# A change to a kernel

A Trainium2 kernel in raw Bass. Each change is traced through the code before it is run; then its result is given, and at the end why.

## The inputs

From the reference program:

~~~python
kernel_name = 'mk_prb_d2_jaxref_r8_60b62a'
~~~

The reference program's inputs, by name, type and shape:

~~~text
L0_attn_hidden_states: float32 [8, 512, 128]
L0_attn_wq: float32 [128, 128]
L0_attn_bq: float32 [128]
L0_attn_wk: float32 [128, 128]
L0_attn_bk: float32 [128]
L0_attn_wv: float32 [128, 128]
L0_attn_bv: float32 [128]
L0_attn_wo: float32 [128, 128]
L0_attn_bo: float32 [128]
L0_ffn_w_router: float32 [128, 8]
L0_ffn_w1: float32 [8, 128, 512]
L0_ffn_b1: float32 [8, 512]
L0_ffn_w2: float32 [8, 512, 128]
L0_ffn_b2: float32 [8, 128]
L1_attn_g1: float32 [128]
L1_attn_Wq: float32 [1024, 128]
L1_attn_Wkv: float32 [128, 128]
L1_attn_Wout: float32 [128, 1024]
L1_attn_g2: float32 [128]
L1_ffn_w_gate: int32 [384, 128]
L1_ffn_w_up: int32 [384, 128]
L1_ffn_w_down: int32 [128, 384]
~~~

## The kernel

This version passes the check below. Parts that the changes do not touch are left out, as marked.

~~~python
from contextlib import ExitStack
import concourse.bass as bass
from concourse import mybir
ALU = mybir.AluOpType
ACT = mybir.ActivationFunctionType
AX = mybir.AxisListType
F32 = mybir.dt.float32
F32R = mybir.dt.float32r
BF16 = mybir.dt.bfloat16
I32 = mybir.dt.int32
U32 = mybir.dt.uint32
P = 128
B = 8
T = 512
E = 128
NT = T // P
EPS = 1e-5
NEG = -1e30
LOWEST = -3e38
H0, D0 = 16, 8
HG = 4
G = H0 // HG
ROW_KLO, ROW_QLO, ROW_MAX = 8, 16, 24
ROW_SUMLO = 4
QSCALE0 = D0 ** -0.5
BAND = [(0, 384, 0, 128), (0, 512, 0, 0), (0, 512, 1, 0), (128, 384, 1, 0)]
BAND_T = [(0, 384, 0), (0, 512, 384), (0, 512, 896), (128, 384, 1408)]
HALF0 = 896
PV_ORDER = (1, 2, 0, 3)
NE, F0 = 8, 512
FC = F0 // P
TT = B * NT
TURN_B = 4
TURNS_B = -(-(TT + NE - 1) // TURN_B)
NS = TURNS_B * TURN_B
AT_B1, AT_W2, AT_B2, EXPERT = F0, F0 + FC, 2 * F0 + FC, 2 * F0 + FC + E
INV = 8
ROUNDER = 1.5 * 2 ** 23
PAD = TT // 2
H1, D1 = 16, 64
NP = H1 // 2
QB, PB = 3, 4
QSCALE1, NORM_EPS, ROOT_SCALE = 16.0, 1e-12, 4.0
HID = 384
HC = HID // P
DEQUANT = 1.0 / 127.0
DR, AR = 3, 2
PER_N = dict(n_full=11, n_free=11, own=6, var=1, veps=1, rstd=1, xn=1, xcopied=1, halved=8, parted=8,
# ... lines 49 to 55 stand in the diff
PER_C = dict(squared=6, d_full=24, d_free=23, a_full=35, a_free=35, own=24, var=1, veps=1, rstd=1,
             sums=6, lens=6, q_n=6, h1=3, masked=24, pv=4, g_free=2, inverted=1, fin=1, stored=16)
CREDITED = dict(d_free=1, a_free=1, g_free=1, sums=1, h1=1, r_free=1, added=1, n_free=1, parted=1, q_max=1, xcopied=1, stored=1, pv=1,
                xt_free=1, y_full=1, y_free=1, staged=2, out0=1, out1=1, out2=1, out3=1)
N_POOL, N_SETUP, N_SETUP_ALL, N_FIRST, N_LATER = 23, 17, 19, 29, 10
N_LATE = 38
N_SORT = 9
class Signal:
    def __init__(self, ctx, nc, phase, name, per):
        self.name = f"{phase}_{name}"
        self.sem = ctx.enter_context(nc.semaphore(self.name))
        self.most = 0
        self.per, self.credit, self.n = per, CREDITED.get(name, 0), 0
    def add(self, k):
        self.n += k
        self.most = max(self.most, self.n)
        return k
    def restart(self):
        self.n = 0
    def at(self, b, k):
        return b * self.per + (k + self.credit)
class Ring:
    def __init__(self, full, free, slots):
        self.full, self.free, self.slots = full, free, slots
        self.number = {}
    def fillable(self, b, what):
        n = self.number.setdefault(what, len(self.number))
        return self.free.at(b, max(n - len(self.slots) + 1, 0))
    def slot(self, what):
        return self.slots[self.number[what] % len(self.slots)]
    def filled(self, b, what):
        return self.full.at(b, self.number[what] + 1)
    def before(self, b, what):
        return self.free.at(b, self.number[what])
    def emptied(self, b, what, before=0):
        return self.free.at(b, max(self.number[what] + 1 - before, 0))
def two_layers(nc, x, wq, bq, wk, bk, wv, bv, wo, bo, w_router, w1, b1, w2, b2,
               g1, wq1_t, wkv1_t, wout1_t, g2, w_gate_t, w_up_t, w_down_t, tokens_x, slots_y, out):
    x_d = x.rearrange("b (i p) e -> p b i e", p=P)
    out_d = out.rearrange("b (i p) e -> b p i e", p=P)
    with ExitStack() as ctx:
        def sb(name, shape, dt=F32):
            return ctx.enter_context(nc.sbuf_tensor(name, shape, dt))
        def sem(name):
            return ctx.enter_context(nc.semaphore(name))
        banks_d = [ctx.enter_context(nc.psum_tensor(f"ring_d{n}", [P, T], F32)) for n in range(DR)]
        gather = ctx.enter_context(nc.psum_tensor("gather", [P, T], F32))
        banks_a = [ctx.enter_context(nc.psum_tensor(f"ring_a{n}", [P, 2 * T], F32)) for n in range(AR)]
        wq_rep, wk_rep = sb("wq_rep", [P, G, HG, 4, D0]), sb("wk_rep", [P, G, HG, 4, D0])
        wv_sb, wo_sb = sb("wv_sb", [P, E]), sb("wo_sb", [P, E])
        bq_col, bk_col, bk_in = sb("bq_col", [P, G]), sb("bk_col", [P, G]), sb("bk_in", [P, G])
        bv_all, bo_all, g2_all = sb("bv_all", [P, E]), sb("bo_all", [P, E]), sb("g2_all", [P, E])
        g1_col = sb("g1_col", [P, 1])
        router_sb = sb("router_sb", [P, NE])
        wq1_sb = sb("wq1_sb", [P, H1 * D1])
        wkv1_sb = sb("wkv1_sb", [P, 2 * D1])
        wout1_sb = sb("wout1_sb", [P, NP, E])
        wffn = sb("wffn", [P, 3, HID])
        ident = sb("ident", [P, P])
        qlo_neg, klo_neg, ones_row, sumlo_neg = (sb(n, [P, 1]) for n in ("qlo_neg", "klo_neg", "ones_row", "sumlo_neg"))
        rows4 = sb("rows4", [P, 4, HG])
        masks = sb("masks", [P, 2, T], BF16)
        rev_e = sb("rev_e", [P, NT, NE])
        pick_sum = sb("pick_sum", [P, HG, 32])
        spread = sb("spread", [P, NP, P], F32R)
        x_all = sb("x_all", [P, B, NT, E])
        xn_all = sb("xn_all", [P, TT, E])
        gate_all = sb("gate_all", [P, TT, NE])
        wgt_all = sb("wgt_all", [P, TT])
        slots, slots_now = sb("slots", [P, TT], U32), sb("slots_now", [P, NT], U32)
        tokens, tokens_now = sb("tokens", [P, NS], U32), sb("tokens_now", [P, TURN_B], U32)
        xn, xn_t = sb("xn", [P, NT, E]), sb("xn_t", [P, T])
        stats, mv = sb("stats", [P, NT, 6]), sb("mv", [P, NT, 2])
        veps, rstd = sb("veps", [P, NT]), sb("rstd", [P, NT])
        exponents = sb("exponents", [P, NT + H1])
        full, hi = sb("full", [P, T]), sb("hi", [P, T], F32R)
        k_rows, q_rows = sb("k_rows", [P, G, T], F32R), sb("q_rows", [P, G, T], F32R)
        q_max = sb("q_max", [P, 2, T], F32R)
        rows = sb("rows", [P, H0, T], F32R)
        v_aug = sb("v_aug", [P, NT, H0, 32])
        dump = sb("dump", [P, 2, T], BF16)
        mx = sb("mx", [P, HG, NT])
        m_cols = sb("m_cols", [P, NT, HG, 32])
        arena = sb("arena", [P, 16384])
        o_raw, o_t = sb("o_raw", [P, T]), sb("o_t", [P, T])
        rden = sb("rden", [P, NT, HG])
        o_n, acc = sb("o_n", [P, NT, E]), sb("acc", [P, NT, E])
# ... lines 143 to 149 left out
        experts = arena[:, 0:NE * EXPERT].rearrange("p (e n) -> p e n", e=NE)
        b_at = NE * EXPERT
        staged = arena[:, b_at:b_at + TURN_B * EXPERT].rearrange("p (u n) -> p u n", u=TURN_B)
        sort_at = b_at + EXPERT
        b_at += TURN_B * EXPERT
        hidden = arena[:, b_at:b_at + 2 * F0].rearrange("p (u c t) -> p u c t", u=2, c=FC)
        at_tile = arena[:, b_at:b_at + TT * NS].rearrange("p (t s) -> p t s", t=TT)
        x_in = arena[:, b_at + 1024:b_at + 1536].rearrange("p (u e) -> p u e", u=TURN_B)
        x_t = arena[:, b_at + 1536:b_at + 1792].rearrange("p (u t) -> p u t", u=2)
        y_out = arena[:, b_at + 1792:b_at + 2304].rearrange("p (u e) -> p u e", u=TURN_B)
# ... lines 160 to 191 left out
        ones, before, steps = sort_view(P), sort_view(P), sort_view(TT)
# ... lines 193 to 211 left out
        s_x0, s_x, s_pool, s_set, s_phase = sem("first_x_in"), sem("x_in"), sem("pool_setup"), sem("dve_setup"), sem("phase_done")
        n_first, n_later, n_pool, n_set = [0], [0], [0], [0]
        def signals(phase, per):
# ... lines 215 to 219 left out
            if phase == "R":
                s["R"] = Ring(s["r_full"], s["r_free"], [banks_a[n][:, at:at + T] for n in range(AR) for at in (0, T)])
                return s
            if phase == "N":
                s["N"] = Ring(s["n_full"], s["n_free"], banks_d[2:])
                s["k_dma"] = [s["k_dma0"], s["k_dma1"], s["k_dma2"], s["k_dma3"]]
                return s
            s["D"] = Ring(s["d_full"], s["d_free"], banks_d if phase == "C" else banks_d[:2])
            if phase != "L":
                s["A"] = Ring(s["a_full"], s["a_free"], banks_a)
            return s
        SN, SL, SA = signals("N", PER_N), signals("L", PER_L), signals("A", PER_A)
        SB, SR, SC = signals("B", PER_B), signals("R", PER_R), signals("C", PER_C)
# ... lines 233 to 244 left out
        def _(pe):
            pe.wait_ge(s_pool, N_POOL)
            def mm(out, lhs, rhs, start=True, stop=True):
                return pe.matmul(out, lhs, rhs, start=start, stop=stop, skip_group_check=True)
            def turn(slot, tile_of, n=NT):
                return [pe.transpose(slot[:, i * P:(i + 1) * P], tile_of(i), ident[:]) for i in range(n)][-1]
            pe.wait_ge(s_set, N_SETUP)
            credit(pe, SA["pv"])
            def turn_x0(b):
                N = SN["N"]
                SN["n_full"].restart()
# ... lines 256 to 258 left out
            def project(b, which, g, w):
# ... lines 260 to 262 left out
                mm(N.slot((which, g))[:], w[:, g].rearrange("p h c d -> p (h c d)"), xn_t[:]).then_inc(N.full.sem, N.full.add(1))
            def project_v(b):
                N = SN["N"]
                pe.wait_ge(N.free.sem, N.fillable(b, "v"))
                [mm(N.slot("v")[:, i * P:(i + 1) * P], xn_t[:, i * P:(i + 1) * P], wv_sb[:])
                 for i in range(NT)][-1].then_inc(N.full.sem, N.full.add(1))
            def route(b):
                N = SN["N"]
                pe.wait_ge(N.free.sem, N.fillable(b, "logits"))
                [mm(N.slot("logits")[:, i * NE:(i + 1) * NE], xn_t[:, i * P:(i + 1) * P], router_sb[:])
                 for i in range(NT)][-1].then_inc(N.full.sem, N.full.add(1))
            def score_rows(s, t, b, g, i, heads):
# ... lines 275 to 279 left out
                for h in heads:
                    pe.wait_ge(D.free.sem, D.fillable(t, ("max", g, i, h)))
                    mm(D.slot(("max", g, i, h))[:, 0:many], q_rows[:, g, i * P:(i + 1) * P],
# ... lines 283 to 288 left out
            def attend(b, last):
                s = SA
                D, A = s["D"], s["A"]
                for name in ("d_full", "a_full", "pv"):
                    s[name].restart()
                def score_cols(g, h, half):
                    pe.wait_ge(A.free.sem, A.fillable(b, ("probs", HG * g + h, half)))
                    sl = A.slot(("probs", HG * g + h, half))
                    for j in (2 * half, 2 * half + 1):
                        first, many, at = BAND_T[j]
                        at += 128 if half == 0 else -HALF0
                        ins = mm(sl[:, at:at + many], rows[:, HG * g + h, j * P:(j + 1) * P],
                                 q_max[:, g % 2, first:first + many])
                    ins.then_inc(A.full.sem, A.full.add(1))
                def values(g, js):
# ... lines 304 to 307 left out
                    for j in js:
                        first, many, at = BAND_T[j]
                        for h in range(HG):
                            ins = mm(gather[32 * h:32 * h + 32, first:first + many], v_aug[:, j, HG * g + h, :],
                                     probs[:, (HG * g + h) % 8, at:at + many],
                                     start=(j == PV_ORDER[0]), stop=(j == PV_ORDER[-1]))
                    if js[-1] == PV_ORDER[-1]:
                        ins.then_inc(s["pv"].sem, s["pv"].add(1))
# ... lines 316 to 319 left out
                for g in range(G):
# ... lines 321 to 324 left out
                    for i in range(NT):
                        for heads, half in (((0, 1), 0), ((2,), 1), ((3,), None)):
# ... lines 327 to 331 left out
                            if g and i == 0 and half == 0:
                                pe.wait_ge(s["q_max"].sem, s["q_max"].at(b, g))
                            if half is not None:
                                score_cols(g, i, half)
# ... lines 336 to 357 left out
                        turn_x0(b + 1)
                values(G - 1, PV_ORDER)
                if not last:
                    project_v(b + 1)
                turn_out(G - 1)
                pe.wait_ge(D.free.sem, D.emptied(b, ("o.T", G - 1)))
                pe.wait_ge(D.free.sem, D.fillable(b, "heads.T"))
                turn(D.slot("heads.T"), lambda i: o_n[:, i, :]).then_inc(D.full.sem, D.full.add(1))
                pe.wait_ge(D.free.sem, D.emptied(b, "heads.T"))
                pe.wait_ge(D.free.sem, D.fillable(b, "attended"))
                [mm(D.slot("attended")[:, i * P:(i + 1) * P], o_t[:, i * P:(i + 1) * P], wo_sb[:])
                 for i in range(NT)][-1].then_inc(D.full.sem, D.full.add(1))
            turn_x0(0)
            for g in range(2):
                project(0, "k", g, wk_rep)
                project(0, "q", g, wq_rep)
            for i in range(NT):
                score_rows(SL, 0, 0, 0, i, range(HG))
            route(0)
            project_v(0)
            turn_max(SL, 0, 0)
            pe.wait_ge(s_later, 16 * N_LATER)
            with pe.Fori(0, B - 1) as b:
                attend(b, last=False)
            attend(B - 1, last=True)
            phase_end(pe, 1)
            s = SB
            pe.wait_ge(s_sort_const, 2)
            pe.wait_ge(s_sort, 1)
            mm(banks_d[0][:, 0:NE * TT], before, hot_e.rearrange("p e t -> p (e t)"))
            mm(banks_d[0][:, NE * TT:2 * NE * TT], ones, hot_e.rearrange("p e t -> p (e t)")).then_inc(s_rank, 1)
            for t in range(TT):
                if t % INV == 0:
                    pe.wait_ge(s_hot, t // INV + 1)
                    pe.wait_ge(s_rows, t // INV + 1)
                ins = mm(banks_d[2][:, 0:2 * NS], at_place[:, t], parts[:, t].rearrange("p a s -> p (a s)"),
# ... lines 394 to 430 stand in the diff
                s = SR
                R = s["R"]
                if behind:
                    pe.wait_ge(SC["a_free"].sem, SC["A"].emptied(b - 1, ("probs", NP - 1, 2)))
                for name, src, ready in (("xn.T", xn, s["xn"]), ("xa.T", xa, s["xa"])):
                    pe.wait_ge(ready.sem, ready.at(b, 1))
                    pe.wait_ge(R.free.sem, R.fillable(b, name))
                    turn(R.slot(name), lambda i: src[:, i, :]).then_inc(R.full.sem, R.full.add(1))
            def project_kv(b):
                R = SR["R"]
                pe.wait_ge(R.free.sem, R.emptied(b, "xa.T"))
                pe.wait_ge(R.free.sem, R.fillable(b, "k|v"))
                sl = R.slot("k|v")
                [mm(sl[:, i * P:(i + 1) * P], xa_t[:, i * P:(i + 1) * P], wkv1_sb[:])
                 for i in range(NT)][-1].then_inc(R.full.sem, R.full.add(1))
            def q_of(n, slot):
                return [mm(slot[:, i * P:(i + 1) * P], xa_t[:, i * P:(i + 1) * P], wq1_sb[:, n * P:(n + 1) * P])
                        for i in range(NT)][-1]
            def first_q(b):
                R = SR["R"]
                for n in range(2):
                    pe.wait_ge(R.free.sem, R.fillable(b, ("q", n)))
                    q_of(n, R.slot(("q", n))).then_inc(R.full.sem, R.full.add(1))
            def turn_k(b):
                s = SR
                R = s["R"]
                pe.wait_ge(s["k_n"].sem, s["k_n"].at(b, 1))
                for a in range(2):
                    pe.wait_ge(R.free.sem, R.fillable(b, ("k.T", a)))
                    turn(R.slot(("k.T", a)),
                         lambda i: k_nat[:, a, i].rearrange("p r d -> p (r d)").bitcast(F32)).then_inc(R.full.sem, R.full.add(1))
            def attend(b, last):
                s = SC
                D, A = s["D"], s["A"]
                for name in ("d_full", "a_full", "pv"):
                    s[name].restart()
                if not last:
                    SR["r_full"].restart()
# ... lines 469 to 471 left out
                def gate_up(c):
                    pe.wait_ge(A.free.sem, A.fillable(b, ("gu", c)))
                    sl = A.slot(("gu", c))
                    [mm(sl[:, n * T:(n + 1) * T], wffn[:, n, c * P:(c + 1) * P], xn_t[:])
                     for n in range(2)][-1].then_inc(A.full.sem, A.full.add(1))
                def turn_q(n):
# ... lines 478 to 483 left out
                    [pe.transpose(sl[:, c * T + i * P:c * T + (i + 1) * P],
                                  q_nat[:, n % 2, 2 * i + c].rearrange("p a d -> p (a d)").bitcast(F32), ident[:])
                     for c in range(2) for i in range(NT)][-1].then_inc(A.full.sem, A.full.add(1))
                def stacked(out, j, q):
                    mm(out, k_stack[:, 0, j * P:(j + 1) * P], q, stop=False)
                    return mm(out, k_stack[:, 1, j * P:(j + 1) * P], q, start=False)
# ... lines 490 to 504 left out
                def values1(n):
# ... lines 506 to 508 left out
                    [mm(sl[D1 * c:D1 * c + D1, j * P:T], v1[:, j, :], p_of(n, c, j), start=(j == 0), stop=(j == NT - 1))
                     for j in range(NT) for c in range(2)][-1].then_inc(D.full.sem, D.full.add(1))
                def sums1(m):
                    if m == 0:
                        pe.wait_ge(s["g_free"].sem, s["g_free"].at(b, 0))
                    for j in range(NT):
                        for h in range(HG):
                            ins = mm(gather[32 * h:32 * h + 32, j * P:T], pick_sum[:, m, :], p_of(2 * m + h // 2, h % 2, j),
                                     start=(m == 0 and j == 0), stop=(m == NP // 2 - 1 and j == NT - 1))
                    ins.then_inc(s["pv"].sem, s["pv"].add(1))
# ... lines 519 to 541 left out
                [mm(sl[:, i * P:(i + 1) * P], h1[:, c, i * P:(i + 1) * P],
# ... lines 543 to 547 left out
                def spread_sums(n):
                    pe.wait_ge(D.free.sem, D.fillable(b, ("1/sum", n)))
                    mm(D.slot(("1/sum", n))[:], spread[:, n, :], rsum_rows).then_inc(D.full.sem, D.full.add(1))
# ... lines 551 to 554 left out
                for n in range(NP):
# ... lines 556 to 558 left out
                    ins = [mm(gather[:, i * P:(i + 1) * P], o1[:, n, i * P:(i + 1) * P], wout1_sb[:, n, :],
                              start=(n == 0 and i == 0), stop=(n == NP - 1)) for i in range(NT)][-1]
                    if n == NP - 1:
                        ins.then_inc(D.full.sem, D.full.add(1))
# ... lines 563 to 569 left out
            with pe.Fori(0, B - 1) as b:
# ... lines 571 to 573 left out
        def _(sp):
# ... lines 575 to 590 left out
            first(bv_all[:], bv.rearrange("(a e) -> a e", a=1).to_broadcast([P, E]))
            sp.wait_ge(s_set, 5)
            def pad_k(b, g):
                s = SN
                s["k_dma"][g].restart()
# ... lines 596 to 604 left out
            for t, v in ((bo_all, bo), (g2_all, g2)):
                later(t[:], v.rearrange("(a e) -> a e", a=1).to_broadcast([P, E]))
# ... lines 607 to 613 left out
            with sp.Fori(0, B - 1) as b:
# ... lines 615 to 622 left out
            for dst, src in ((experts[:, :, 0:F0], w1.rearrange("e d f -> d e f")),
                             (experts[:, :, AT_B1:AT_W2], b1.rearrange("e (f c) -> f e c", c=FC)),
                             (experts[:, :, AT_W2:AT_B2], w2.rearrange("e (f c) d -> f e (c d)", c=FC)),
                             (experts[:, :, AT_B2:EXPERT], b2.rearrange("(a e) d -> a e d", a=1).to_broadcast([P, NE, E]))):
# ... lines 627 to 629 left out
            y_rows = slots_y.rearrange("(b u p) e -> u p b e", u=TURN_B, p=P)
            with sp.Fori(1, TURNS_B) as b:
                for u in range(TURN_B):
                    sp.wait_ge(s["y_free"].sem, s["y_free"].at(b, u - 3))
                    sp.dma_start(y_rows[u][:, bass.ds(b - 1, 1)].rearrange("p o e -> p (o e)"), y_out[:, u]).then_inc(s["out"][u].sem, s["out"][u].add(16))
            for u in range(TURN_B):
                sp.wait_ge(s["y_free"].sem, s["y_free"].at(TURNS_B - 1, u + 1))
                sp.dma_start(y_rows[u, :, TURNS_B - 1], y_out[:, u]).then_inc(s["out"][u].sem, 16)
# ... lines 638 to 640 left out
            with sp.Fori(0, B) as b:
                sp.wait_ge(s["fin"].sem, s["fin"].at(b, 1))
                sp.dma_start(out_d[bass.ds(b, 1)].rearrange("o p i e -> (o p) i e"), fin).then_inc(s["stored"].sem, s["stored"].add(16))
            sp.wait_ge(s["stored"].sem, 16 * B + 1)
        @block.gpsimd
        def _(pool):
            def step(ins):
                ins.then_inc(s_pool, 1)
# ... lines 649 to 660 left out
            step(pool.memset(ident[:], 0.0))
            keep(ident[:], ALU.not_equal, 1.0, 0, [[-1, P]], 1)
# ... lines 663 to 677 left out
            def x_root(b):
                for name in ("veps", "rstd", "xcopied"):
                    SN[name].restart()
                root(SN, 1, b)
            def keep_x(b):
                s = SN
                pool.wait_ge(s["xn"].sem, s["xn"].at(b, 1))
                pool.tensor_copy(xn_all[:, bass.ds(b * NT, NT), :], xn[:]).then_inc(s["xcopied"].sem, s["xcopied"].add(1))
            def attend(b, last):
                s = SA
                s["masked"].restart()
                for h in range(H0):
                    for half in range(2):
                        pool.wait_ge(s["A"].free.sem, s["A"].emptied(b, ("probs", h, half)))
                        apart(pool)
                        at = 256 if half == 0 else HALF0
                        v = arena[:, (h % 8) * 2 * HALF0 + at:(h % 8) * 2 * HALF0 + at + 1024] \
                            .rearrange("p (j t) -> p j t", j=2)[:, :, 0:P]
                        pool.affine_select(
                            out=v, in_=v, compare_op=ALU.is_ge, fill=0.0, base=0,
                            pattern=[[0, 2], [-1 if half == 0 else 1, P]], channel_multiplier=1 if half == 0 else -1).then_inc(s["masked"].sem, s["masked"].add(1))
# ... lines 699 to 705 left out
            def late(ins):
                ins.then_inc(s_late, 1)
# ... lines 708 to 716 left out
            with pool.Fori(0, B - 1) as b:
# ... lines 718 to 721 left out
            for ins in (
# ... lines 723 to 737 left out
                ins().then_inc(s_sort_const, 1)
# ... lines 739 to 752 left out
            def fetch_inputs(u):
                pool.indirect_dma_start(x_in[:, u, :], None, tokens_x, bass.IndirectOffsetOnAxis(
# ... lines 755 to 757 left out
            fetch_tokens(tokens[:, 0:TURN_B])
            pool.wait_ge(SB["turn"].sem, SB["turn"].at(0, 1))
            for u in range(TURN_B):
                fetch_inputs(u)
            SB["turn"].restart()
            with pool.Fori(1, TURNS_B) as b:
                for u in range(TURN_B):
                    pool.wait_ge(SB["in"][u].sem, SB["in"][u].at(b, 0))
                apart(pool)
                fetch_tokens(tokens[:, bass.ds(b * TURN_B, TURN_B)])
                for u in range(TURN_B):
                    pool.wait_ge(SB["turn"].sem, SB["turn"].at(b, 1))
                    pool.wait_ge(SB["xt_full"].sem, SB["xt_full"].at(b, u - 3))
                    apart(pool)
                    fetch_inputs(u)
            for u in range(TURN_B):
                SB["in"][u].add(16)
            for u in range(TURN_B):
                pool.wait_ge(SB["out"][u].sem, SB["out"][u].at(TURNS_B, 0))
            phase_end(pool, 2)
            def fetch_slots(b):
                s = SR
                s["picked"].restart()
                s["back"].restart()
                pool.wait_ge(s["added"].sem, s["added"].at(b, 0))
                apart(pool)
                pool.tensor_copy(slots_now[:], slots[:, bass.ds(b * NT, NT)]).then_inc(s["picked"].sem, s["picked"].add(1))
            def fetch(b, tiles_of):
# ... lines 786 to 788 left out
                for i in tiles_of:
                    pool.indirect_dma_start(y_back[:, i, :], None, slots_y, bass.IndirectOffsetOnAxis(
# ... lines 791 to 799 left out
            def attend(b, last):
                s = SC
                for name in ("veps", "rstd", "lens", "masked"):
                    s[name].restart()
                for name in () if last else ("veps", "rstd", "lens"):
                    SR[name].restart()
                for n in range(NP):
# ... lines 807 to 809 left out
                    for third, spans in enumerate((((0, 512),), ((896, 512),), ((1792, 256), (2304, 128)))):
                        pool.wait_ge(s["A"].free.sem, s["A"].emptied(b, ("probs", n, third)))
                        apart(pool)
                        for lo, gap in spans:
                            v = arena[:, at + lo:at + lo + 2 * gap].rearrange("p (j t) -> p j t", j=2)[:, :, 0:P]
                            ins = pool.affine_select(out=v, in_=v, compare_op=ALU.is_ge, fill=0.0, base=0,
                                                     pattern=[[0, 2], [1, P]], channel_multiplier=-1)
                        ins.then_inc(s["masked"].sem, s["masked"].add(1))
# ... lines 818 to 835 left out
            with pool.Fori(0, B - 1) as b:
# ... lines 837 to 839 left out
        def _(act):
# ... lines 841 to 849 left out
            def x_turned0(b):
                N = SN["N"]
                SN["halved"].restart()
# ... lines 853 to 864 left out
            def expl(b):
                s = SN
                s["lge"].restart()
                act.wait_ge(s["lg"].sem, s["lg"].at(b, 1))
                act.activation(lge[:], lg[:], ACT.Exp).then_inc(s["lge"].sem, s["lge"].add(1))
            def attend(b, last):
                s = SA
                A = s["A"]
                s["a_free"].restart()
                s["g_free"].restart()
                def out_rows(g):
# ... lines 876 to 878 left out
                    act.activation(o_raw[:], gather[:], ACT.Copy).then_inc(s["g_free"].sem, s["g_free"].add(1))
                for g in range(G):
                    ahead = g + 2 < G or not last
                    b_ahead = b + (g + 2) // G
                    for i in range(HG):
                        h = HG * g + i
                        for half in range(2):
                            act.wait_ge(A.full.sem, A.filled(b, ("probs", h, half)))
                            sl = A.slot(("probs", h, half))
                            if half == 0:
                                act.wait_ge(s["pv"].sem, s["pv"].at(b, max(g - 1, 0)))
                            act.activation(probs[:, h % 8, half * HALF0:(half + 1) * HALF0],
                                           sl[:, 128:1024] if half == 0 else sl[:, 0:HALF0], ACT.Exp).then_inc(A.free.sem, A.free.add(1))
                        if i == 0 and ahead:
                            halve(b_ahead, "k", (g + 2) % G, bk_col, 1.0)
                        if g > 1 and i == 0:
                            out_rows(g - 2)
                        if g + 1 == G and i == 2:
                            out_rows(g - 1)
                        if i == 2 and ahead:
                            halve(b_ahead, "q", (g + 2) % G, bq_col, QSCALE0)
                    if g == 1 and not last:
                        x_turned0(b + 1)
                if not last:
                    expl(b + 1)
                out_rows(G - 1)
            x_turned0(0)
            for g in range(2):
                halve(0, "k", g, bk_col, 1.0)
                halve(0, "q", g, bq_col, QSCALE0)
            expl(0)
            with act.Fori(0, B - 1) as b:
                attend(b, last=False)
            attend(B - 1, last=True)
            phase_end(act, 1)
            s = SB
            for t in range(0, TT, INV):
                act.wait_ge(s_tiled, t // INV + 1)
# ... lines 917 to 925 stand in the diff
            phase_end(act, 2)
            credit(act, SC["a_free"])
            def move_x(b):
                s = SR
                s["moved"].restart()
                act.wait_ge(s["r_full"].sem, s["R"].filled(b, "xn.T"))
                act.activation(xn_t[:], s["R"].slot("xn.T"), ACT.Copy).then_inc(s["moved"].sem, s["moved"].add(1))
            def move_kv(b):
                s = SR
                act.wait_ge(s["r_full"].sem, s["R"].filled(b, "k|v"))
                kv = tiles(s["R"].slot("k|v"))
                act.activation(v1, kv[:, :, D1:2 * D1], ACT.Copy)
                act.activation(kf, kv[:, :, 0:D1], ACT.Copy)
                act.activation(kn, kv[:, :, 0:D1], ACT.Square).then_inc(s["moved"].sem, s["moved"].add(1))
            def move_k(b):
                s = SR
                for a in range(2):
                    act.wait_ge(s["r_full"].sem, s["R"].filled(b, ("k.T", a)))
                    act.activation(k_stack[:, a, :], s["R"].slot(("k.T", a)), ACT.Copy).then_inc(s["moved"].sem, s["moved"].add(1))
            def first_squares(b):
                s = SR
                s["squared"].restart()
                for n in range(2):
                    act.wait_ge(s["r_full"].sem, s["R"].filled(b, ("q", n)))
                    if n:
                        act.wait_ge(s["sums"].sem, s["sums"].at(b, 2))
                    act.activation(q_sq.rearrange("p g d -> p (g d)"), s["R"].slot(("q", n)),
                                   ACT.Square).then_inc(s["squared"].sem, s["squared"].add(1))
            def attend(b, last):
                s = SC
                D, A = s["D"], s["A"]
                s["a_free"].restart()
                s["squared"].restart()
                def squares(n):
                    act.wait_ge(D.full.sem, D.filled(b, ("q", n)))
                    if n == 2:
                        act.wait_ge(SR["sums"].sem, SR["sums"].at(b, 3))
# ... lines 963 to 1002 left out
            with act.Fori(0, B - 1) as b:
# ... lines 1004 to 1006 left out
        def _(dve):
            def setup(ins):
                ins.then_inc(s_set, 1)
# ... lines 1010 to 1014 left out
            def row_stats(s, src, b):
                for i in range(NT):
                    ins = dve.bn_stats(stats[:, i, :], src(i))
                ins.then_inc(s["own"].sem, s["own"].add(1))
                dve.wait_ge(s["own"].sem, s["own"].at(b, s["own"].n))
                apart(dve)
                for i in range(NT):
                    ins = dve.bn_aggr(mv[:, i, :], stats[:, i, :])
                ins.then_inc(s["var"].sem, s["var"].add(1))
            def row_apply(s, k, src, dst, b):
                dve.wait_ge(s["rstd"].sem, s["rstd"].at(b, k))
                dve.wait_ge(s["var"].sem, s["var"].at(b, k))
                for i in range(NT):
                    ins = dve.tensor_scalar(dst[:, i, :], src(i), mv[:, i, 0:1], rstd[:, i:i + 1], ALU.subtract, ALU.mult)
                return ins
            credit(dve, SA["d_free"], SL["d_free"], SN["parted"])
            def x_of(b):
                return x_all[:, bass.ds(b, 1)].rearrange("p o i e -> p (o i) e")
            def x_stats(b):
                for name in ("own", "var"):
                    SN[name].restart()
                row_stats(SN, lambda i: x_of(b)[:, i, :], b)
            def normalise_x(b):
                s = SN
                for name in ("xn", "parted", "lg", "gate"):
                    s[name].restart()
# ... lines 1041 to 1053 left out
            def gate(b):
# ... lines 1055 to 1060 left out
                ins = dve.tensor_tensor(lg[:], lv, lmx[:].unsqueeze(2).to_broadcast([P, NT, NE]), ALU.subtract)
                ins.then_inc(N.free.sem, 1)
# ... lines 1063 to 1074 left out
                dve.tensor_tensor(gate_all[:, bass.ds(b * NT, NT)], hot[:],
# ... lines 1076 to 1101 left out
            def attend(b, last):
                s = SA
                D, A = s["D"], s["A"]
                for name in ("d_free", "own", "mcol", "q_max"):
                    s[name].restart()
# ... lines 1107 to 1151 left out
                ins = dve.tensor_tensor(acc[:], tiles(D.slot("attended")), bo_all[:].unsqueeze(1).to_broadcast([P, NT, E]), ALU.add)
                ins.then_inc(D.free.sem, D.free.add(1))
# ... lines 1154 to 1192 left out
            with dve.Fori(0, B - 1) as b:
# ... lines 1194 to 1199 left out
            def sorted_step(ins):
                ins.then_inc(s_sort, 1)
# ... lines 1202 to 1204 left out
            rank = banks_d[0][:, 0:NE * TT].rearrange("p (e t) -> p e t", e=NE)
            total = banks_d[0][:, NE * TT:2 * NE * TT].rearrange("p (e t) -> p e t", e=NE)
# ... lines 1207 to 1235 left out
            sorted_step(dve.tensor_scalar(tile_half, slot_f, -(P - 1) / 2, 1.0 / P, ALU.add, ALU.mult))
            dve.wait_ge(s_sort, n_sort[0])
            sorted_step(dve.tensor_scalar(tile_big, tile_half, ROUNDER, None, ALU.add))
            dve.wait_ge(s_sort, n_sort[0])
            sorted_step(dve.tensor_scalar(tile_f, tile_big, -ROUNDER, None, ALU.add))
            dve.wait_ge(s_sort, n_sort[0])
            sorted_step(dve.scalar_tensor_tensor(out=place, in0=tile_f, scalar=-float(P), in1=slot_f, op0=ALU.mult, op1=ALU.add))
            dve.wait_ge(s_sort, n_sort[0])
            for t in range(0, TT, INV):
                some = slice(t, t + INV)
                dve.tensor_tensor(at_tile[:, some], tile_no[:, 0:NS, 0].unsqueeze(1).to_broadcast([P, INV, NS]),
                                  tile_f[:, some].unsqueeze(2).to_broadcast([P, INV, NS]), ALU.is_equal).then_inc(s_tiled, 1)
                sorted_step(dve.tensor_tensor(at_place[:, some], column_no.unsqueeze(1).to_broadcast([P, INV, P]),
                                              place[:, some].unsqueeze(2).to_broadcast([P, INV, P]), ALU.is_equal))
                dve.wait_ge(s_tiled, t // INV + 1)
                dve.wait_ge(s_sort, n_sort[0])
                dve.tensor_tensor(tile_steps[:, some], at_tile[:, some], steps[:, some].unsqueeze(2).to_broadcast([P, INV, NS]),
                                  ALU.mult).then_inc(s_hot, 1)
            sorted_step(dve.tensor_tensor(end_e, base_e, many_tiles, ALU.add))
            dve.wait_ge(s_sort, n_sort[0])
            sorted_step(dve.tensor_tensor(tile_past, tile_no, end_e.unsqueeze(1).to_broadcast([P, NS + 2, NE]), ALU.is_ge))
            dve.wait_ge(s_sort, n_sort[0])
            sorted_step(dve.reduce_sum(expert_f, tile_past, AX.X))
            dve.wait_ge(s_sort, n_sort[0])
            sorted_step(dve.tensor_scalar(tile_expert, expert_f, float(NE - 1), None, ALU.min))
            dve.wait_ge(s_sort, n_sort[0])
            def stage(tile, u):
                e = dve.value_load(tile_expert[0:1, tile], min_val=0, max_val=NE - 1)
                return dve.tensor_copy(staged[:, u], experts[:, bass.ds(e, 1)].rearrange("p o n -> p (o n)"))
            dve.wait_ge(s_inverse, 1)
            sorted_step(dve.tensor_copy(token_f, banks_d[2][:, NS:2 * NS]))
            dve.wait_ge(s_sort, n_sort[0])
            sorted_step(dve.tensor_tensor(token_f, banks_d[2][:, 0:NS], token_f, ALU.add))
            dve.wait_ge(s_sort, n_sort[0])
            dve.tensor_copy(tokens[:], token_f).then_inc(s_tokens, 1)
            dve.wait_ge(s_w12, 64)
# ... lines 1272 to 1301 stand in the diff
                dve.wait_ge(s["lens"].sem, s["lens"].at(b, k))
                dve.tensor_scalar(length, length, scale, NORM_EPS, ALU.mult, ALU.max).then_inc(s["own"].sem, s["own"].add(1))
                dve.wait_ge(s["own"].sem, s["own"].at(b, s["own"].n))
                dve.reciprocal(dst, length).then_inc(s["own"].sem, s["own"].add(1))
                dve.wait_ge(s["own"].sem, s["own"].at(b, s["own"].n))
            def add_experts(b):
                s = SR
                dve.wait_ge(s["back"].sem, s["back"].at(b, 16 * NT))
                dve.tensor_tensor(y_back, y_back, wgt_all[:, bass.ds(b * NT, NT)].unsqueeze(2).to_broadcast([P, NT, E]),
                                  ALU.mult).then_inc(s["own"].sem, s["own"].add(1))
                dve.wait_ge(s["own"].sem, s["own"].at(b, s["own"].n))
                dve.tensor_tensor(x_of(b), x_of(b), y_back, ALU.add).then_inc(s["added"].sem, s["added"].add(1))
                dve.wait_ge(s["added"].sem, s["added"].at(b, 1))
            def x_turned(b):
                R = SR["R"]
                dve.wait_ge(SR["moved"].sem, SR["moved"].at(b, 1))
                dve.sem_inc(R.free.sem, R.free.add(1))
                dve.wait_ge(R.full.sem, R.filled(b, "xa.T"))
                dve.tensor_scalar(xa_t[:], R.slot("xa.T"), g1_col[:, 0:1], None, ALU.mult).then_inc(R.free.sem, R.free.add(1))
            def kv_out(b):
                s = SR
                R = s["R"]
                dve.wait_ge(s["moved"].sem, s["moved"].at(b, 2))
                dve.sem_inc(R.free.sem, R.free.add(1))
                dve.reduce_sum(ksum[:], kn, AX.X).then_inc(s["sums"].sem, s["sums"].add(1))
            def k_unit(b):
                s = SR
                inverse(s, klen[:], ksum[:], 1, b, 1.0)
                dve.scalar_tensor_tensor(out=kn, in0=kf, scalar=ROOT_SCALE, in1=ksum[:].unsqueeze(2).to_broadcast([P, NT, D1]),
                                         op0=ALU.mult, op1=ALU.mult).then_inc(s["own"].sem, s["own"].add(1))
                dve.wait_ge(s["own"].sem, s["own"].at(b, s["own"].n))
                twice = kn.unsqueeze(2).to_broadcast([P, NT, 2, D1])
                dve.tensor_copy(k_nat[:, 0], twice).then_inc(s["own"].sem, s["own"].add(1))
                dve.wait_ge(s["own"].sem, s["own"].at(b, s["own"].n))
                dve.tensor_tensor(k_nat[:, 1], twice, k_nat[:, 0].bitcast(F32), ALU.subtract).then_inc(s["k_n"].sem, s["k_n"].add(1))
            def q_sums(s, k, b):
# ... lines 1338 to 1359 left out
            def attend(b, last):
                s = SC
                D, A = s["D"], s["A"]
                for name in ("d_free", "own", "var", "sums", "q_n", "h1", "g_free", "inverted", "fin"):
                    s[name].restart()
                for name in () if last else ("r_free", "own", "var", "xn", "xa", "sums", "q_n", "k_n", "added"):
                    SR[name].restart()
# ... lines 1367 to 1397 left out
                if not last:
                    x_turned(b + 1)
                dve.wait_ge(s["pv"].sem, s["pv"].at(b, NP // 2))
                dve.reciprocal(rsum, gather[:]).then_inc(s["g_free"].sem, s["g_free"].add(1))
# ... lines 1402 to 1424 left out
                row_stats(s, lambda i: gather[:, i * P:(i + 1) * P], b)
                row_apply(s, 1, lambda i: gather[:, i * P:(i + 1) * P], y1, b).then_inc(s["g_free"].sem, s["g_free"].add(1))
                dve.wait_ge(s["g_free"].sem, s["g_free"].at(b, 2))
                dve.tensor_tensor(y1, y1, g2_all[:].unsqueeze(1).to_broadcast([P, NT, E]), ALU.mult).then_inc(s["own"].sem, s["own"].add(1))
# ... lines 1429 to 1438 left out
            x_turned(0)
# ... lines 1440 to 1446 left out
            with dve.Fori(0, B - 1) as b:
# ... lines 1448 to 1455 left out
def kernel(**inputs):
# ... lines 1457 to 1475 left out
    args.append(nc.dram_tensor("tokens_x", (TT * P, E), F32, kind="Internal").ap())
    args.append(nc.dram_tensor("slots_y", (NS * P, E), F32, kind="Internal").ap())
    args.append(nc.dram_tensor("out_0", (B, T, E), F32, kind="ExternalOutput").ap())
# ... lines 1479 to 1481 left out
~~~

## The check

Each version is built for the chip and then run in the instruction-level simulator with its race detector on. The run must end, and the outputs must be finite and agree with the reference within bounds. A version can fail by a data race, a semaphore race, a deadlock, NaN or inf, wrong values, a read of memory that it has not written, or a refusal by the build. The simulator fills memory that was never written with NaN and refuses most reads of bytes that still belong to an earlier tile. The race detector takes semaphore waits and drains, with what follows from them, as order. Queue order serves between TensorE's matmuls and transposes, except in the row-tile case below; on another engine it does not order a compute instruction's write after an earlier compute instruction's read, whatever the distance. It also counts as data races, when nothing orders them, two engines on one PSUM bank and 32-partition quadrant, reads included; two matmuls from different row tiles of one tiling mode into one bank and quadrant; and two Pool instructions in which different Q7 cores both read or both write the same 16 partitions, the cores being counted from each operand's start partition. A wait on an engine's compute instruction covers its earlier compute instructions. Most reads of SBUF or PSUM bytes last written under another tensor's name are refused, padding included.

## Change 1, to the kernel above

~~~diff
--- before.py
+++ after.py
@@ -49,7 +49,7 @@
              k_dma0=16 * HG, k_dma1=16 * HG, k_dma2=16 * HG, k_dma3=16 * HG, lg=1, lge=1, gate=1)
 PER_L = dict(d_full=17, d_free=17, own=1, mcol=1)
 PER_A = dict(d_full=74, d_free=74, a_full=32, a_free=32, own=9, mcol=G, q_max=G, masked=32, pv=G, g_free=G)
-PER_B = dict(xt_full=4, xt_free=4, staged=4, h_full=4, h_free=4, y_full=4, y_free=4,
+PER_B = dict(xt_full=4, xt_free=4, staged=4, h_full=4 * FC, h_free=4, y_full=4, y_free=4,
              turn=1, in0=16, in1=16, in2=16, in3=16, out0=16, out1=16, out2=16, out3=16)
 PER_R = dict(r_full=7, r_free=7, own=13, var=2, veps=2, rstd=2, xn=1, xa=1, squared=2, sums=3, lens=3, q_n=2, k_n=1, moved=4,
              picked=1, back=16 * NT, added=1)
@@ -394,37 +394,44 @@
                          start=(t == 0), stop=(t == TT - 1))
             ins.then_inc(s_inverse, 1)
             credit(pe, s["y_full"])
-            with pe.Fori(0, TURNS_B) as b:
-                def x_turned(u):
-                    pe.wait_ge(s["in"][u].sem, s["in"][u].at(b, 16))
-                    pe.wait_ge(s["xt_free"].sem, s["xt_free"].at(b, max(u - 1, 0)))
-                    pe.transpose(banks_d[u % 2][:, 0:P], x_in[:, u], ident[:]).then_inc(s["xt_full"].sem, s["xt_full"].add(1))
-                def up(u):
-                    pe.wait_ge(s["xt_free"].sem, s["xt_free"].at(b, u + 1))
-                    pe.wait_ge(s["staged"].sem, s["staged"].at(b, u - 1))
-                    for c in range(FC):
-                        ins = mm(banks_a[u % 2][:, c * P:(c + 1) * P],
-                                 staged[:, u, 0:F0].rearrange("p (f c) -> p c f", c=FC)[:, c], x_t[:, u % 2])
-                    ins.then_inc(s["h_full"].sem, s["h_full"].add(1))
-                def down(u):
-                    pe.wait_ge(s["h_free"].sem, s["h_free"].at(b, u + 1))
-                    pe.wait_ge(s["y_free"].sem, s["y_free"].at(b, max(u - 1, 0)))
-                    for c in range(FC):
-                        ins = mm(banks_a[u % 2][:, T:T + E], hidden[:, u % 2, c],
-                                 staged[:, u, AT_W2 + c * E:AT_W2 + (c + 1) * E], start=(c == 0), stop=(c == FC - 1))
-                    ins.then_inc(s["y_full"].sem, s["y_full"].add(1))
-                x_turned(0)
-                x_turned(1)
-                up(0)
-                up(1)
-                x_turned(2)
-                x_turned(3)
-                down(0)
-                down(1)
-                up(2)
-                up(3)
-                down(2)
-                down(3)
+            def x_turned(b, u):
+                pe.wait_ge(s["in"][u].sem, s["in"][u].at(b, 16))
+                pe.wait_ge(s["xt_free"].sem, s["xt_free"].at(b, max(u - 1, 0)))
+                pe.transpose(banks_d[u % 2][:, 0:P], x_in[:, u], ident[:]).then_inc(s["xt_full"].sem, s["xt_full"].add(1))
+            def up(b, u):
+                pe.wait_ge(s["xt_free"].sem, s["xt_free"].at(b, u + 1))
+                pe.wait_ge(s["staged"].sem, s["staged"].at(b, u - 1))
+                for c in range(FC):
+                    mm(banks_a[u % 2][:, c * P:(c + 1) * P], staged[:, u, 0:F0].rearrange("p (f c) -> p c f", c=FC)[:, c],
+                       x_t[:, u % 2]).then_inc(s["h_full"].sem, s["h_full"].add(1))
+            def down(b, u):
+                pe.wait_ge(s["h_free"].sem, s["h_free"].at(b, u + 1))
+                pe.wait_ge(s["y_free"].sem, s["y_free"].at(b, max(u - 1, 0)))
+                for c in range(FC):
+                    ins = mm(banks_a[u % 2][:, T:T + E], hidden[:, u % 2, c],
+                             staged[:, u, AT_W2 + c * E:AT_W2 + (c + 1) * E], start=(c == 0), stop=(c == FC - 1))
+                ins.then_inc(s["y_full"].sem, s["y_full"].add(1))
+            def run_experts(b, last):
+                for name in ("xt_full", "h_full", "y_full"):
+                    s[name].restart()
+                up(b, 0)
+                up(b, 1)
+                x_turned(b, 2)
+                x_turned(b, 3)
+                down(b, 0)
+                down(b, 1)
+                up(b, 2)
+                up(b, 3)
+                if not last:
+                    x_turned(b + 1, 0)
+                    x_turned(b + 1, 1)
+                down(b, 2)
+                down(b, 3)
+            x_turned(0, 0)
+            x_turned(0, 1)
+            with pe.Fori(0, TURNS_B - 1) as b:
+                run_experts(b, last=False)
+            run_experts(TURNS_B - 1, last=True)
             phase_end(pe, 2)
             credit(pe, SC["pv"])
             def turn_x(b, behind=True):
@@ -917,9 +924,9 @@
                 act.activation(tile_rows[:, t:t + INV], at_tile[:, t:t + INV], ACT.Copy, scale=token_no[:, 0:1]).then_inc(s_rows, 1)
             with act.Fori(0, TURNS_B) as b:
                 for u in range(TURN_B):
-                    act.wait_ge(s["h_full"].sem, s["h_full"].at(b, u + 1))
                     act.wait_ge(s["y_full"].sem, s["y_full"].at(b, max(u - 2 + 1, 0)))
                     for c in range(FC):
+                        act.wait_ge(s["h_full"].sem, s["h_full"].at(b, FC * u + c + 1))
                         ins = act.activation(hidden[:, u % 2, c], banks_a[u % 2][:, c * P:(c + 1) * P], ACT.Relu,
                                              bias=staged[:, u, AT_B1 + c:AT_B1 + c + 1])
                     ins.then_inc(s["h_free"].sem, s["h_free"].add(1))
@@ -1272,30 +1279,38 @@
             for u in range(2):
                 stage(slice(u, u + 1), u).then_inc(s["staged"].sem, 1)
             credit(dve, s["xt_free"], s["y_free"])
-            with dve.Fori(0, TURNS_B) as b:
-                def x_copied(u):
-                    dve.wait_ge(s["xt_full"].sem, s["xt_full"].at(b, u + 1))
-                    dve.tensor_copy(x_t[:, u % 2], banks_d[u % 2][:, 0:P]).then_inc(s["xt_free"].sem, s["xt_free"].add(1))
-                def stage_ahead(u):
-                    dve.wait_ge(s["y_free"].sem, s["y_free"].at(b, u - u % 2))
-                    stage(bass.ds(b * TURN_B + (u + 2), 1), (u + 2) % TURN_B).then_inc(s["staged"].sem, s["staged"].add(1))
-                def y_stored(u):
-                    dve.wait_ge(s["y_full"].sem, s["y_full"].at(b, u + 1))
-                    dve.wait_ge(s["out"][u].sem, s["out"][u].at(b, 0))
-                    dve.tensor_tensor(y_out[:, u], banks_a[u % 2][:, T:T + E], staged[:, u, AT_B2:EXPERT], ALU.add) \
-                        .then_inc(s["y_free"].sem, s["y_free"].add(1))
-                x_copied(0)
-                x_copied(1)
-                stage_ahead(0)
-                stage_ahead(1)
-                x_copied(2)
-                x_copied(3)
-                y_stored(0)
-                y_stored(1)
-                stage_ahead(2)
-                stage_ahead(3)
-                y_stored(2)
-                y_stored(3)
+            def x_copied(b, u):
+                dve.wait_ge(s["xt_full"].sem, s["xt_full"].at(b, u + 1))
+                dve.tensor_copy(x_t[:, u % 2], banks_d[u % 2][:, 0:P]).then_inc(s["xt_free"].sem, s["xt_free"].add(1))
+            def stage_ahead(b, u):
+                dve.wait_ge(s["y_free"].sem, s["y_free"].at(b, u - u % 2))
+                stage(bass.ds(b * TURN_B + (u + 2), 1), (u + 2) % TURN_B).then_inc(s["staged"].sem, s["staged"].add(1))
+            def y_stored(b, u):
+                dve.wait_ge(s["y_full"].sem, s["y_full"].at(b, u + 1))
+                dve.wait_ge(s["out"][u].sem, s["out"][u].at(b, 0))
+                dve.tensor_tensor(y_out[:, u], banks_a[u % 2][:, T:T + E], staged[:, u, AT_B2:EXPERT], ALU.add) \
+                    .then_inc(s["y_free"].sem, s["y_free"].add(1))
+            def run_experts(b, last):
+                for name in ("xt_free", "staged", "y_free"):
+                    s[name].restart()
+                stage_ahead(b, 0)
+                stage_ahead(b, 1)
+                x_copied(b, 2)
+                x_copied(b, 3)
+                y_stored(b, 0)
+                y_stored(b, 1)
+                stage_ahead(b, 2)
+                stage_ahead(b, 3)
+                if not last:
+                    x_copied(b + 1, 0)
+                    x_copied(b + 1, 1)
+                y_stored(b, 2)
+                y_stored(b, 3)
+            x_copied(0, 0)
+            x_copied(0, 1)
+            with dve.Fori(0, TURNS_B - 1) as b:
+                run_experts(b, last=False)
+            run_experts(TURNS_B - 1, last=True)
             phase_end(dve, 2)
             credit(dve, SC["d_free"], SC["g_free"], SC["sums"], SC["h1"], SR["added"], SR["r_free"], SR["sums"])
             def inverse(s, length, dst, k, b, scale):
~~~

### Trace

1. The hunks in order.
 - `PER_B`: `h_full` goes from 4 to `4 * FC` = 16 per turn (FC = 4).
 - PE: `x_turned`, `up` and `down` take `b`. `up` now puts one `h_full` increment on each of its four matmuls. `run_experts` moves the transposes of tiles 0 and 1 of the next turn ahead of `down(b, 2)`, with a prologue and a last turn outside the loop. It touches `banks_d[0..1]`, `banks_a[0..1]`, `x_in`, `x_t`, `hidden` and the `xt_*`, `h_*`, `y_*`, `staged`, `in` semaphores.
 - ACT: the single wait `h_full.at(b, u + 1)` before the chunk loop becomes a wait `FC * u + c + 1` before each chunk's activation.
 - DVE: the same software pipelining of `x_copied`, with restarts of `xt_free`, `staged`, `y_free`.

2. Counts of the transposes. TT = 32, NE = 8, so TURNS_B = ceil(39/4) = 10 and NS = 40. `xt_full` gets 2 in the prologue, 4 in each of nine loop turns (tiles 2, 3, then 0, 1 of the next) and 2 in the last: 40 = 4 * 10. At turn b, tile u is increment 4b+u+1, which is what `x_copied(b, u)` awaits through `at(b, u + 1)`. The four per loop body match `xt_full=4`. `xt_free` has one credit and the same sequence; the last value is 41 on both the signalling and the waiting side. The counting agrees.

3. Does the early transpose overwrite a bank still being read? `x_turned(b + 1, 0)` waits `xt_free.at(b + 1, 0)` = 4b+5, which with the credit means all four copies of turn b. `x_copied(b, 2)` and `x_copied(b, 3)` are those last copies, so `banks_d[0]` and `banks_d[1]` are empty. In the prologue `at(0, 0)` = 1 is met by the credit. Tile 1 waits the same value, and it uses the other bank. Tile 2 waits 4b+2, tile 0's copy; tile 3 waits 4b+3. Closed by these waits.

4. Does the early copy overwrite `x_t` while an `up` reads it? `x_copied(b + 1, 0)` writes `x_t[:, 0]`, last read by `up(b, 2)`. It waits for the transpose `x_turned(b + 1, 0)`, issued on PE after `up(b, 3)`; a wait on a compute instruction covers the engine's earlier compute instructions. `x_copied(b, 2)` awaits a transpose issued after `up(b, 0)` and `up(b, 1)`. Both reads are therefore finished.

5. Can the engines lock? On PE, `x_turned(b + 1, 0)` needs `in[0].at(b + 1, 16)`. Pool, at its turn b+1, waits `xt_full.at(b + 1, u - 3)` = 4b+u+2-1 = 4(b+1)+u-3, which is tile u of turn b: already turned. Pool's wait `in[u].at(b + 1, 0)` concerns turn b's gathers. PE's `up(b, 2)` needs `staged.at(b, 1)` = 4b+3 with credit 2, the result of `stage_ahead(b, 0)`, first in the DVE body. `stage_ahead(b, 0)` waits `y_free.at(b, 0)` = 4b+1, all the earlier `y_stored`. `stage_ahead(b, 2)` waits two stores of turn b, just issued before it. DVE's early `x_copied` needs transposes that PE issues before `down(b, 2)`. No cycle shows.

6. The gathered `x_in[:, u]` can be refilled only after the `xt_full` wait of step 5, hence after its transpose. `stage_ahead(b, 2)` rewrites `staged[:, 0]`, whose readers are `up(b, 0)`, ACT's bias read, `down(b, 0)` and `y_stored(b, 0)`. Its `y_free` wait covers the store, which awaited `y_full`, which followed `h_free`. The chain holds.

7. The `h_full` numbers. `up(b, u)` chunk c makes the increment 16b + 4u + c + 1; ACT awaits exactly `at(b, FC * u + c + 1)`. First trip: 1, 2, 3, 4; turn 4, tile 2: 73 to 76; last, turn 9, tile 3: 157 to 160. Each chunk's data are finished before its activation, so no stale read of `x_t` products occurs.

8. What of the bank around the chunk? The write is `mm(banks_a[u % 2][:, c * P:(c + 1) * P], ...)` and the read `act.activation(hidden[:, u % 2, c], banks_a[u % 2][:, c * P:(c + 1) * P], ACT.Relu, ...)`. `banks_a[n]` is [128, 1024] fp32, 4 KiB per partition, so two banks. Columns 0 to 511, the four chunks, are 4 * 128 * 4 = 2048 bytes: one whole bank. At turn 0, tile 0, the matmul of c = 0 raises `h_full` to 1, and ACT may read columns 0-127 on all 128 partitions. PE meanwhile has c = 1, 2, 3 to issue into columns 128-511 of that same bank and the same four quadrants.

9. Does anything order ACT's read of chunk 0 against PE's write of chunk 1? `up` waits only before its loop (`xt_free`, `staged`); no wait stands between the four matmuls. ACT's wait for 1 covers only c = 0; its next wait, for 2, comes after the activation of chunk 0. The first PE wait on ACT is `h_free` in `down`, after all four matmuls. So matmul c = 1 and activation c = 0 are unordered, and likewise c = 2 and c = 3. The Trainium skill's PSUM page states that a TensorE write and a ScalarE read on one bank and quadrant at once collide even on disjoint columns. The old code put its increment on the fourth matmul, so ACT started after the whole bank was written; the change removed that order.

10. Other places. `up(b, 2)` reuses `banks_a[0]` after `down(b, 0)` has waited `h_free` for tile 0, so the reuse is ordered. `down` writes columns 512-639, the second bank, apart from the chunks. DVE's `y_stored` reads that second bank after `y_full`, and the next `down` there waits `y_free.at(b, max(u - 1, 0))`. The pair of step 8 stands alone.

11. Weighing. The pipelining itself closes by the `xt_free` and `xt_full` waits. The split `h_full` leaves PE writes and ACT reads on one bank and quadrant unordered in the very first expert tile, on every schedule, since no wait links them. Finite correct values would not save it from the race detector. The forecast is a data race, reported as a PSUM bank conflict between TensorE and ScalarE in `banks_a[0]`.

Verdict before the run: it fails with a data race (chance of passing: 4 in 100).

### Result

The version failed with a data race.

~~~text
PsumBankConflict: PSUM bank conflict (core 0): Activation READ(ring_a0) and the earlier PE WRITE(ring_a0) both use PSUM bank 4, partitions 0-31, and nothing orders them: the earlier instruction is PE instruction #2056 and engine Activation is only synchronized with PE instructions through #2053.
Prior Instruction I-1246 :  PE Matmult out=[dt.float32@ring_a0_set+384:[[1024, 128], [1, 128]]] in=[dt.float32@arena_set+15408:[[16384, 128], [1, 128]], dt.float32@arena_set+9251:[[16384, 128], [4, 128]]] start_tensor_calc=True stop_tensor_calc=True tile_size=(128, 128) tile_position=(0, 0)  update:S[B_h_full]++1
Current Instruction I-4175 : ACT Activation wait:S[B_h_full]>=R[Activation_tmp_4172] out=[dt.float32@arena_set+13872:[[16384, 128], [1, 128]]] in=[dt.float32@ring_a0_set:[[1024, 128], [1, 128]], dt.float32@arena_set+9760:[[16384, 128], [1, 1]], 1, 0] func=ActivationFunctionType.Relu 
~~~

## Trying a fix

Steps 8 and 9 found this fault. PE instruction #2056 writes ring_a0+384 (chunk 3) while Activation, synchronized only through #2053 (chunk 0), reads column 0 of PSUM bank 4. A repair can finish a bank's matmuls before ACT reads it; separate banks for chunk pairs retain early starts.

~~~diff
--- before.py
+++ after.py
@@ -403,5 +403,6 @@
                 pe.wait_ge(s["staged"].sem, s["staged"].at(b, u - 1))
                 for c in range(FC):
-                    mm(banks_a[u % 2][:, c * P:(c + 1) * P], staged[:, u, 0:F0].rearrange("p (f c) -> p c f", c=FC)[:, c],
+                    up_bank = banks_a[u % 2] if c < FC // 2 else (banks_d[2], gather)[u % 2]
+                    mm(up_bank[:, c * P:(c + 1) * P], staged[:, u, 0:F0].rearrange("p (f c) -> p c f", c=FC)[:, c],
                        x_t[:, u % 2]).then_inc(s["h_full"].sem, s["h_full"].add(1))
             def down(b, u):
@@ -927,6 +928,7 @@
                     act.wait_ge(s["y_full"].sem, s["y_full"].at(b, max(u - 2 + 1, 0)))
                     for c in range(FC):
-                        act.wait_ge(s["h_full"].sem, s["h_full"].at(b, FC * u + c + 1))
-                        ins = act.activation(hidden[:, u % 2, c], banks_a[u % 2][:, c * P:(c + 1) * P], ACT.Relu,
+                        act.wait_ge(s["h_full"].sem, s["h_full"].at(b, FC * u + (FC // 2) * (c // (FC // 2) + 1)))
+                        up_bank = banks_a[u % 2] if c < FC // 2 else (banks_d[2], gather)[u % 2]
+                        ins = act.activation(hidden[:, u % 2, c], up_bank[:, c * P:(c + 1) * P], ACT.Relu,
                                              bias=staged[:, u, AT_B1 + c:AT_B1 + c + 1])
                     ins.then_inc(s["h_free"].sem, s["h_free"].add(1))
~~~

ACT reads chunks 0 and 1 after both are written, while chunks 2 and 3 go to banks_d[2] or gather; the next wait covers that pair. Counts remain 16 per turn, and h_free orders reuse. The new risk is earlier users: s_rows covers ACT's gather reads, and staged covers DVE's token reads of banks_d[2]. No extra PSUM is allocated. The pipelined counts close too, so a pass is likely. Chance of passing: 90 in 100.

The patched version passed the check.

The pass confirms that the two banks per tile and the pairwise waits order these accesses in the simulator; it was not run on a chip. The patch cures the fault and keeps the early transposes. It gives up ACT's start after a single chunk: the read of chunk 0 now waits for chunk 1 too. `h_full` still rises once per matmul, though ACT awaits just the even counts. No other printed place needs mending.

## Why change 1 failed

Two engines must be ordered on a shared PSUM bank and quadrant, even at disjoint columns. The rule is the check's, and the Trainium skill's PSUM page states it too. Before the change, the single increment on the last matmul made ACT wait for the whole bank.

A chip is exposed too: the PSUM page gives `PSUM_COLLISION` and wrong read data for overlapping accesses. Whether these two overlap in time was not run.

The trace in hindsight. The forecast was right, and by the real cause. Steps 8 and 9 decided it.

Step 10's "The pair of step 8 stands alone" holds for the two lines of code that step 8 quotes, but not if read as the one instance it works through, turn 0, tile 0, chunk 0: tiles 1 and 3 repeat the missing order on `banks_a[1]`, and the reads of chunks 1 and 2 meet the later writes as well.

The recounts hold: `xt_free` ends at 41, `h_full` is 73 to 76 for turn 4, tile 2, and 157 to 160 for turn 9, tile 3. The patched version keeps the pipelining that steps 2 to 6 closed, and passes.

To carry over. When one completion increment is split so that a reader may start earlier, check that the matmuls still to come write a different PSUM bank or quadrant than the part being read, or are ordered after that read; disjoint columns of one bank are not enough.
